# Token-conditioned channel mixing, ternary GELU FFN, fake quantization and residual add

A Trainium2 kernel in raw Bass, and a series of changes to it. Each change is traced through the code, then its result is given.

The 8192 rows of `x` go through in 16 blocks of 512 rows: a channel mix with weights gathered by `cond`, then a ternary-weight FFN with GELU, then one global quantization and the residual add. GpSimd gathers weights and reduces across partitions, the tensor engine turns the ternary weights and does the matmuls, and the scalar and vector engines evacuate PSUM, split operands into high and low FP16 parts and apply scales. The FFN outputs stay in `y` and in PSUM, block 14's by way of `yx`, until their global maximum is known. The tail then rounds each of 20 `PIECES`, adds `x` reloaded into buffers that have gone free (`xtail`), and stores from there. Semaphore counts order the engines and the DMAs throughout.

## The inputs

The reference program's inputs, by name, type and shape:

~~~text
x: float32 [128, 64, 512]
itok_B_1_198: int32 [128]
L0_cond_weights: float32 [200, 64, 64]
L0_ffn_W1: float32 [2048, 512]
L0_ffn_b1: float32 [2048]
L0_ffn_W2: float32 [512, 2048]
L0_ffn_b2: float32 [512]
~~~

## The kernel

This version passes the check below.

~~~python
import concourse.bass as bass
from concourse import mybir
from concourse.alu_op_type import AluOpType as ALU
from contextlib import ExitStack
FP32 = mybir.dt.float32
FP16 = mybir.dt.float16
I32 = mybir.dt.int32
I16 = mybir.dt.int16
ACT = mybir.ActivationFunctionType
AX = mybir.AxisListType
RMAX = bass.bass_isa.ReduceOp.max
RADD = bass.bass_isa.ReduceOp.add
P = 128
def build(nc, x, cond, wcond, W1, b1, W2, b2, out):
    B, C, T = x.shape
    S = wcond.shape[0]
    H = W1.shape[0]
    ROWS = B * C
    R = 512
    NB = ROWS // R
    RT = R // P
    KT = T // P
    HT = H // P
    WCH = 4
    HC = HT // WCH
    LOADS = 8
    HL = HT // LOADS
    THRESHOLD, QMAX, EPS = 0.05, 7.0, 1e-8
    TOP = float(2 ** 14)
    TINY = float(2.0 ** -100)
    EXPONENT = 0x7F800000
    MAGIC = 1.5 * 2 ** 23
    HB = 4
    BB = R // C
    HALF = BB // 2
    AHEAD = 6
    TURNS2 = {10: (0, 1), 11: (2, 3), 12: (4, 5), 13: (6, 7), 14: (8, 9), 15: (10, 11)}
    TURNED = sum(len(t) for t in TURNS2.values())
    DIRECT = 2
    x_v = x.rearrange("b c t -> (b c) t").rearrange("(n p) t -> p n t", p=P)
    x_cbt = x.rearrange("b c t -> c b t")
    out_v = out.rearrange("b c t -> (b c) t").rearrange("(n p) t -> p n t", p=P)
    w_rows = wcond.rearrange("s c d -> (s c) d")
    W1_v = W1.rearrange("(j p) t -> p j t", p=P)
    W2_v = W2.rearrange("(n p) h -> p n h", p=P)
    ctx = ExitStack()
    with ctx:
        def sb(name, shape, dt):
            return ctx.enter_context(nc.sbuf_tensor(name, shape, dt))
        def pb(name, shape, dt):
            return ctx.enter_context(nc.psum_tensor(name, shape, dt))
        def sem(name):
            return ctx.enter_context(nc.semaphore(name))
        NY = NB - 2
        y = sb("y", [P, NY, RT, T], FP32)
        yx = sb("yx", [P, RT, T], FP32)
        yc = sb("yc", [P, RT, T], FP32)
        wts = sb("wts", [P, 2 * KT * H + 2 * HT * R], FP16)
        T1T = wts[:, 0:KT * H].rearrange("p (k h) -> p k h", k=KT)
        T2T = wts[:, KT * H:2 * KT * H].rearrange("p (j n) -> p j n", j=HT)
        hsp = wts[:, 2 * KT * H:].rearrange("p (a j r) -> p a j r", a=2, j=HT)
        g = sb("g", [P, HB, R], FP32)
        xs = sb("xs", [P, BB, T], FP16)
        b2b = sb("b2b", [P, T], FP32)
        wg = sb("wg", [P, BB, C], FP32)
        ws = sb("ws", [P, 2, BB, C], FP16)
        condb = sb("condb", [P, B], I32)
        idx = sb("idx", [P, B], I32)
        ids = sb("ids", [P, BB], I32)
        ident = sb("ident", [P, P], FP16)
        ident2 = sb("ident2", [P, P], FP16)
        nident = sb("nident", [P, P], FP16)
        idf = sb("idf", [HT, HT], FP32)
        ones = sb("ones", [P, P], FP16)
        b1r = sb("b1r", [HT, P], FP32)
        b1t = sb("b1t", [P, HT], FP32)
        st = sb("st", [P, 128], FP32)
        ymax = sb("ymax", [P, NB * RT], FP32)
        ALL = slice(0, 2)
        CUT = {0: [(slice(m, m + 1), slice(n, n + 1)) for m in (0, 1) for n in (0, 1)],
               1: [(slice(m, m + 1), ALL) for m in (0, 1)]}
        PIECES = [(b, m, n) for b in range(NB) for m, n in CUT.get(b, [(ALL, ALL)])]
        LAST_OF = {b: i for i, (b, _, _) in enumerate(PIECES)}
        BY_VECTOR = (0, 1, 3)
        def y_of(b):
            return y[:, b, :, :] if b < NY else (yx[:, :, :], psEnd[1])[b - NY]
        def y_piece(b, m, n):
            return (y_of(b) if b < NY else psEnd[b - NY]).rearrange("p (m n) t -> p m n t", m=2)[:, m, n, :]
        def q_piece(b, m, n):
            return y_piece(b, m, n).bitcast(I16).rearrange("p m n (t w) -> p m n t w", w=2)[:, :, :, :, 0]
        def x_piece(b, m, n):
            return xtail[b][:, m, n, :]
        xd = yx[:, :, :]
        csp = yc[:, :, :].bitcast(FP16).rearrange("p r t -> p (r t)")\
            .rearrange("p (a k r) -> p a k r", a=2, k=KT)
        def f16(ap):
            return ap.bitcast(FP16).rearrange("p s r t -> p (s r t)")
        w1abs = y[:, 0:4, :, :].rearrange("p s r t -> p (s r) t")
        w1s = y[:, 4:8, :, :].rearrange("p s r t -> p (s r) t")
        w2s = y[:, 8:12, :, :].rearrange("p s r t -> p (s r t)").rearrange("p (n h) -> p n h", n=RT)
        pos1 = f16(y[:, 12:14, :, :]).rearrange("p (j t) -> p j t", j=HT)
        mask1 = hsp[:, 0, :, :]
        tern2 = f16(y[:, 0:2, :, :]).rearrange("p (n h) -> p n h", n=RT)
        neg2 = f16(y[:, 2:4, :, :]).rearrange("p (n h) -> p n h", n=RT)
        dump_v = y[:, 12, :, :].rearrange("p r t -> p (r t)")
        xdirect = [hsp[:, 1, 0:HT // 2, :].rearrange("p j r -> p (j r)").bitcast(FP32).rearrange("p (r t) -> p r t", r=RT),
                   y[:, 4, :, :]]
        wdirect = ws[:, :, :, :].rearrange("p a b d -> p (a b d)").bitcast(FP32)\
            .rearrange("p (r n) -> p r n", r=RT)
        cf = g[:, :, :]
        def place(ap):
            return ap.rearrange("p (m n t) -> p m n t", m=2, n=2)
        t1_rows = T1T.rearrange("p k h -> p (k h)").bitcast(FP32).rearrange("p (m n w t) -> p w m n t", m=2, n=2, t=T)
        rest = wts[:, KT * H:].bitcast(FP32)
        parts = rest.rearrange("p (w m n t) -> p w m n t", w=3, m=4, n=2)
        xtail = [place(xs[:, :, :].rearrange("p b t -> p (b t)").bitcast(FP32)),
                 t1_rows[:, 0, :, :, :], t1_rows[:, 1, :, :, :],
                 place(yc[:, :, :].rearrange("p r t -> p (r t)")),
                 place(yx[:, :, :].rearrange("p r t -> p (r t)")),
                 place(g[:, :, :].rearrange("p j r -> p (j r)"))]
        xtail += [parts[:, 0:2, 0, :, :], parts[:, 2, 0:2, :, :], parts[:, 0:2, 1, :, :]]
        xtail += [parts[:, 0:2, 2, :, :], parts[:, 2, 2:4, :, :], parts[:, 0:2, 3, :, :]]
        APART = (6, 8, 9, 11)
        XS = len(xtail)
        xtail += [place(y[:, b, :, :].rearrange("p r t -> p (r t)")) for b in range(NB - XS)]
        idt = xs[:, 0, 0:2 * B].bitcast(I32)
        slots = iter(range(128))
        def stat(n=1):
            s = [next(slots) for _ in range(n)]
            return st[:, s[0]:s[0] + n]
        wm1, wm2 = stat(LOADS), stat(RT)
        mx1, mx1r = stat(2), stat(2)
        mx2, mx2r = stat(), stat()
        dl1, nd1, dl2, nd2 = stat(), stat(), stat(), stat()
        rs1, rs1s, rs1r = stat(WCH), stat(), stat()
        n1, n1c, sm1, alpha1, alpha1p = stat(), stat(), stat(), stat(), stat()
        aw2, at2 = stat(RT), stat(RT)
        sum2, sum2r = stat(2), stat(2)
        xw, xwr, bxw, pxw, rxw, sxw = (stat(2) for _ in range(6))
        cinv = stat(2)
        n2c, alpha2 = stat(), stat()
        pm, ms, mr = stat(KT), stat(2), stat(2)
        bc, pc, rc, s_c = stat(), stat(), stat(), stat()
        bh, bh2, ph, rh, s_h = stat(), stat(), stat(), stat(), stat()
        ascale, yscale = stat(), stat()
        ym, ymr, qs, qi = stat(), stat(), stat(), stat()
        magp, zero, first_gelu = stat(), stat(), stat()
        ps = pb("ps", [P, HB + 4, T], FP32)
        psH = ps[:, 0:HB, :]
        psC = ps[:, HB:HB + 2, :].rearrange("p i (k r) -> p (i k) r", k=KT // 2)
        psY = ps[:, HB + 2:, :]
        psC0 = psH[:, 0:2, :].rearrange("p i (k r) -> p (i k) r", k=KT // 2)
        psN = ps[:, HB, :]
        psEnd = [ps[:, 0:HB, :], ps[:, HB:, :]]
        cond_loaded, b1_loaded, b2_loaded = sem("cond_loaded"), sem("b1_loaded"), sem("b2_loaded")
        w1_loaded = [sem(f"w1_loaded{c}") for c in range(LOADS)]
        w2_loaded = [sem(f"w2_loaded{c}") for c in range(RT)]
        w_gathered = [sem("w_gathered0"), sem("w_gathered1")]
        pool_waited = sem("pool_waited")
        pool_step, consts_made, ids_made = sem("pool_step"), sem("consts_made"), sem("ids_made")
        b1_turned, zero_made = sem("b1_turned"), sem("zero_made")
        b1_ready = sem("b1_ready")
        w1abs_made = sem("w1abs_made")
        relu_summed = sem("relu_summed")
        max1_part, max1_all = sem("max1_part"), sem("max1_all")
        max2_part, max2_all = sem("max2_part"), sem("max2_all")
        sum1_part, sum1_all = sem("sum1_part"), sem("sum1_all")
        sum2_part, sum2_all = sem("sum2_part"), sem("sum2_all")
        delta1_ready = sem("delta1_ready")
        t1_made, t2_made = sem("t1_made"), sem("t2_made")
        diagonal_cleared = sem("diagonal_cleared")
        w_turned, w_stored = sem("w_turned"), sem("w_stored")
        n1_counted, w2_counted = sem("n1_counted"), sem("w2_counted")
        n_read = sem("n_read")
        xd_loaded, xdirect_loaded = sem("xd_loaded"), sem("xdirect_loaded")
        xw_part, xw_all, xscale_ready = sem("xw_part"), sem("xw_all"), sem("xscale_ready")
        xhi_made, x_split = sem("xhi_made"), sem("x_split")
        c_made, c_copied = sem("c_made"), sem("c_copied")
        cmax_part, cmax_all = sem("cmax_part"), sem("cmax_all")
        cscale_ready, hscale_ready = sem("cscale_ready"), sem("hscale_ready")
        chi_made, c_split = sem("chi_made"), sem("c_split")
        h_summed, g_made, hhi_made, h_split = sem("h_summed"), sem("g_made"), sem("hhi_made"), sem("h_split")
        quarters_used = sem("quarters_used")
        y_moved = sem("y_moved")
        y_summed, y_stored, y_maxed = sem("y_summed"), sem("y_stored"), sem("y_maxed")
        dve_step = sem("dve_step")
        ymax_part, ymax_all, q_ready = sem("ymax_part"), sem("ymax_all"), sem("q_ready")
        xt_loaded = [sem(f"xt_loaded{b}") for b in range(NB)]
        q_rounded_vector, q_rounded, o_made = sem("q_rounded_vector"), sem("q_rounded"), sem("o_made")
        o_stored = sem("o_stored")
        block = ctx.enter_context(nc.Block())
        @block.sync
        def _(sp):
            def load_direct(b):
                sp.dma_start(xdirect[b], x_v[:, b * RT:(b + 1) * RT, :]).then_inc(xdirect_loaded, 16)
            def load_half(n, first_batch):
                for a in range(2):
                    sp.dma_start(xd[a * C:(a + 1) * C, :, :], x_cbt[:, bass.ds(first_batch, HALF), :])\
                        .then_inc(xd_loaded, 16)
            sp.dma_start(condb[:, :], cond.rearrange("(a b) -> a b", a=1).to_broadcast([P, B])).then_inc(cond_loaded, 16)
            for c in range(LOADS):
                sp.dma_start(w1s[:, c * HL:(c + 1) * HL, :], W1_v[:, c * HL:(c + 1) * HL, :]).then_inc(w1_loaded[c], 16)
            load_direct(0)
            sp.wait_ge(w_gathered[1], 16 * HALF)
            for n in range(RT):
                sp.dma_start(w2s[:, n, :], W2_v[:, n, :]).then_inc(w2_loaded[n], 16)
            load_half(0, DIRECT * BB)
            sp.wait_ge(t1_made, WCH)
            sp.wait_ge(w1abs_made, LOADS)
            load_direct(1)
            with sp.Fori(1, 2 * (NB - DIRECT)) as n:
                sp.wait_ge(x_split, n)
                load_half(n, n * HALF + DIRECT * BB)
            def transfers(b, m, n):
                cut = [slice(i, i + 1) for i in range(m.start, m.stop)] if b in APART else [m]
                return [(slice(b * RT + 2 * c.start + n.start, b * RT + 2 * (c.stop - 1) + n.stop), x_piece(b, c, n), n) for c in cut]
            def rows_of(view, rows, n):
                return view[:, rows, :].rearrange("p (m n) t -> p m n t", n=n.stop - n.start)
            def load_tail(b):
                for rows, to, n in transfers(b, ALL, ALL):
                    sp.dma_start(to, rows_of(x_v, rows, n)).then_inc(xt_loaded[b], 16)
            sp.wait_ge(c_made, 2 * NB)
            load_tail(0)
            sp.wait_ge(h_summed, NB * HT - HT // 2)
            load_tail(1)
            sp.wait_ge(h_summed, NB * HT)
            for b in range(2, 4):
                load_tail(b)
            sp.wait_ge(y_moved, 1)
            sp.wait_ge(y_maxed, (NB - 1) * RT)
            load_tail(4)
            sp.wait_ge(h_split, NB * HT)
            load_tail(5)
            sp.wait_ge(quarters_used, 1)
            load_tail(6)
            sp.wait_ge(quarters_used, 2)
            load_tail(7)
            load_tail(8)
            sp.wait_ge(quarters_used, 3)
            load_tail(9)
            sp.wait_ge(y_summed, NB * RT)
            load_tail(10)
            load_tail(11)
            stores = 0
            for i, (b, m, n) in enumerate(PIECES):
                sp.wait_ge(o_made, i + 1)
                for rows, source, cols in transfers(b, m, n):
                    sp.dma_start(rows_of(out_v, rows, cols), source).then_inc(o_stored, 16)
                    stores += 1
                if i == LAST_OF[b] and b < NB - XS:
                    load_tail(b + XS)
            sp.wait_ge(o_stored, 16 * stores)
        @block.gpsimd
        def _(pool):
            steps = [0]
            def link(ins):
                steps[0] += 1
                ins.then_inc(pool_step, 1)
                pool.wait_ge(pool_step, steps[0])
            nc.gpsimd.iota(idx[0:C, :], [[0, B]], base=0, channel_multiplier=1)
            link(nc.gpsimd.iota(idx[C:P, :], [[0, B]], base=0, channel_multiplier=1))
            pool.wait_ge(cond_loaded, 16)
            link(nc.gpsimd.tensor_scalar(idt, condb[:, :], 0.0, float(S), ALU.is_lt, ALU.mult))
            link(nc.gpsimd.tensor_tensor(idt, idt, condb[:, :], ALU.add))
            link(nc.gpsimd.tensor_scalar(idt, idt, 0.0, float(S - 1), ALU.max, ALU.min))
            link(nc.gpsimd.tensor_scalar(idt, idt, float(C), None, ALU.mult))
            link(nc.gpsimd.tensor_tensor(idx[:, :], idx[:, :], idt, ALU.add))
            def gather(b, columns, direct=False):
                nc.gpsimd.tensor_copy(ids[:, :], columns).then_inc(ids_made, 1)
                pool.wait_ge(ids_made, b + 1)
                pool.sem_inc(pool_waited, 1)
                for j in range(BB):
                    side = slice(j % 2 * C, (j % 2 + 1) * C)
                    nc.gpsimd.indirect_dma_start(
                        out=wdirect[side, j // 2, side] if direct else wg[:, j, :], out_offset=None, in_=w_rows[:, :],
                        in_offset=bass.IndirectOffsetOnAxis(ap=ids[0:C if direct else P, j:j + 1],
                                                            axis=0)).then_inc(w_gathered[j // HALF], 16)
            pool.wait_ge(diagonal_cleared, 1)
            gather(0, idx[:, 0:BB], direct=True)
            nc.gpsimd.memset(ident[:, :], 0.0)
            nc.gpsimd.memset(ident2[:, :], 0.0)
            nc.gpsimd.memset(nident[:, :], 0.0)
            nc.gpsimd.memset(idf[:, :], 0.0)
            link(nc.gpsimd.memset(ones[:, :], 1.0))
            for m, n, v in ((idf, HT, 1.0), (ident, P, 1.0), (ident2, P, 2.0), (nident, P, -1.0)):
                link(nc.gpsimd.affine_select(out=m[:, :], in_=m[:, :], compare_op=ALU.not_equal, fill=v,
                                             base=0, pattern=[[-1, n]], channel_multiplier=1))
            pool.sem_inc(consts_made, 1)
            def all_max(part, count, out_ap, in_ap, all_sem):
                pool.wait_ge(part, count)
                pool.sem_inc(pool_waited, 1)
                nc.gpsimd.partition_all_reduce(out_ap, in_ap, P, RMAX).then_inc(all_sem, 1)
            def all_max_c(b):
                all_max(cmax_part, b + 1, mr, ms, cmax_all)
            all_max(max1_part, 1, mx1r, mx1, max1_all)
            all_max_c(0)
            pool.wait_ge(sum1_part, 1)
            nc.gpsimd.partition_all_reduce(rs1r, rs1s, P, RADD).then_inc(sum1_all, 1)
            all_max(max2_part, 1, mx2r, mx2, max2_all)
            pool.wait_ge(c_made, 2)
            gather(1, idx[:, BB:2 * BB], direct=True)
            pool.wait_ge(sum2_part, 1)
            nc.gpsimd.partition_all_reduce(sum2r, sum2, P, RADD).then_inc(sum2_all, 1)
            def block_step(i, columns):
                all_max_c(i + 1)
                gather(i + 2, columns)
                for h in range(2):
                    all_max(xw_part, 2 * i + 1 + h, xwr, xw, xw_all)
            block_step(0, idx[:, 2 * BB:3 * BB])
            with pool.Fori(1, NB - 2) as i:
                pool.wait_ge(x_split, 2 * i)
                block_step(i, idx[:, bass.ds((i + 2) * BB, BB)])
            all_max_c(NB - 1)
            pool.wait_ge(ymax_part, 1)
            nc.gpsimd.partition_all_reduce(ymr, ym, P, RMAX).then_inc(ymax_all, 1)
        @block.tensor
        def _(pe):
            def condition(b, half, direct=False):
                if direct:
                    pe.wait_ge(xdirect_loaded, 16 * b + 16)
                    pe.wait_ge(w_gathered[half], 16 * HALF * (b + 1))
                else:
                    pe.wait_ge(x_split, 2 * (b - DIRECT) + half + 1)
                if not (direct and b == 0):
                    pe.wait_ge(c_copied, 2 * b + half)
                for k in range(KT):
                    tk = slice(k * P, (k + 1) * P)
                    if direct:
                        for j in range(RT // 2):
                            r = half * RT // 2 + j
                            o = (psC0 if b == 0 and half == 1 else psC)[:, k, j * P:(j + 1) * P]
                            last = nc.tensor.matmul(o, xdirect[b][:, r, tk], wdirect[:, r, :], start=True, stop=True)
                        continue
                    for j in range(HALF):
                        n = half * HALF + j
                        for a in range(2):
                            last = nc.tensor.matmul(psC[:, k, j * C:(j + 1) * C], xs[:, n, tk], ws[:, a, n, :],
                                                    start=(a == 0), stop=(a == 1))
                last.then_inc(c_made, 1)
            def first(b, j, wait_bank=True):
                if wait_bank:
                    pe.wait_ge(g_made, HT * b + j - HB + 1)
                for k in range(KT):
                    if j == 0 and k % (KT // 2) == 0:
                        pe.wait_ge(c_split, 2 * b + k // (KT // 2) + 1)
                    for a in range(2):
                        last = nc.tensor.matmul(psH[:, j % HB, :], T1T[:, k, j * P:(j + 1) * P], csp[:, a, k, :],
                                                start=(k == 0 and a == 0), stop=(k == KT - 1 and a == 1))
                last.then_inc(h_summed, 1)
            def second(b, r, wait_bank=True):
                if wait_bank:
                    pe.wait_ge(y_stored, RT * b + r - 1)
                for j in range(HT):
                    if r == 0:
                        pe.wait_ge(h_split, HT * b + j + 1)
                    for a in range(2):
                        last = nc.tensor.matmul(psY[:, r % 2, :], hsp[:, a, j, r * P:(r + 1) * P], T2T[:, j, :],
                                                start=(j == 0 and a == 0), stop=(j == HT - 1 and a == 1))
                last.then_inc(y_summed, 1)
            def count1(c):
                pe.wait_ge(t1_made, c + 1)
                for j in range(c * HC, (c + 1) * HC):
                    last = nc.tensor.matmul(psN, ones[:, :], mask1[:, j, :], start=(j == 0), stop=(j == HT - 1))
                if c == WCH - 1:
                    last.then_inc(n1_counted, 1)
            def turn(n, pieces):
                if n >= 2:
                    pe.wait_ge(w_stored, n - 1)
                for q, piece in enumerate(pieces):
                    for m, (part, factor) in enumerate(piece):
                        last = nc.tensor.matmul(psY[:, n % 2, q * P:(q + 1) * P], part, factor[:, :],
                                                start=(m == 0), stop=(m == len(piece) - 1))
                last.then_inc(w_turned, 1)
            def turn1(j):
                pe.wait_ge(t1_made, j // HC + 1)
                tk = [slice(k * P, (k + 1) * P) for k in range(KT)]
                turn(j, [((pos1[:, j, t], ident2), (mask1[:, j, t], nident)) for t in tk])
            def turn2(j):
                pe.wait_ge(t2_made, j // HC + 1)
                turn(HT + j, [((tern2[:, n, j * P:(j + 1) * P], ident),) for n in range(RT)])
            pe.wait_ge(consts_made, 1)
            pe.wait_ge(b1_loaded, 16)
            nc.tensor.transpose(psY[:, 0, 0:HT], b1r[:, :], idf[:, :]).then_inc(b1_turned, 1)
            condition(0, 0, direct=True)
            condition(0, 1, direct=True)
            pe.wait_ge(b1_ready, 1)
            pe.wait_ge(c_copied, 1)
            count1(0)
            count1(1)
            for j in range(HC):
                turn1(j)
            count1(2)
            count1(3)
            for j in range(HC, AHEAD):
                turn1(j)
            pe.wait_ge(c_copied, 2)
            for j in range(HT):
                pe.wait_ge(w_stored, j + 1)
                first(0, j, wait_bank=j >= HB)
                if AHEAD + j < HT:
                    turn1(AHEAD + j)
                for n in TURNS2.get(j, ()):
                    turn2(n)
            condition(1, 0, direct=True)
            for j in range(TURNED, HT):
                turn2(j)
            pe.wait_ge(w_stored, 2 * HT)
            def block_step(i, first_block):
                if not first_block:
                    condition(i + 1, 0)
                second(i, 0, wait_bank=not first_block)
                condition(i + 1, 1, direct=first_block)
                second(i, 1, wait_bank=not first_block)
                for r in range(2, RT):
                    second(i, r)
                for j in range(HT):
                    first(i + 1, j)
            block_step(0, True)
            with pe.Fori(1, NB - 1) as i:
                block_step(i, False)
            def last_second(r, j, last):
                for a in range(2):
                    ins = nc.tensor.matmul(psEnd[1][:, r, :], hsp[:, a, j, r * P:(r + 1) * P], T2T[:, j, :],
                                           start=(j == 0 and a == 0), stop=(last and a == 1))
                return ins
            pe.wait_ge(y_stored, RT * (NB - 1))
            pe.wait_ge(c_copied, 2 * NB)
            for j in range(3 * HT // 4):
                pe.wait_ge(h_split, HT * (NB - 1) + j + 1)
                for r in range(RT):
                    ins = last_second(r, j, False)
                if j % (HT // 4) == HT // 4 - 1:
                    ins.then_inc(quarters_used, 1)
            for r in range(RT):
                for j in range(3 * HT // 4, HT):
                    if r == 0:
                        pe.wait_ge(h_split, HT * (NB - 1) + j + 1)
                    ins = last_second(r, j, j == HT - 1)
                ins.then_inc(y_summed, 1)
        @block.scalar
        def _(act):
            act.dma_start(b1r[:, :], b1.rearrange("(j p) -> j p", p=P)).then_inc(b1_loaded, 16)
            act.dma_start(b2b[:, :], b2.rearrange("(a n) -> a n", a=1).to_broadcast([P, T])).then_inc(b2_loaded, 16)
            def copy_c(b, half, direct=False):
                act.wait_ge(c_made, 2 * b + half + 1)
                rows = slice(half * HALF * C, (half + 1) * HALF * C)
                bank = psC0 if direct and b == 0 and half == 1 else psC[:, :, :]
                nc.scalar.activation(cf[:, :, rows], bank, ACT.Copy,
                                     scale=1.0 if direct else cinv[:, half:half + 1]).then_inc(c_copied, 1)
            def high_x(n, half):
                act.wait_ge(xscale_ready, n + 1)
                js = slice(half * HALF, (half + 1) * HALF)
                nc.scalar.activation(xs[:, js, :], xd, ACT.Copy, scale=sxw[:, 0:1])
                nc.scalar.activation(ws[:, 0, js, :], wg[:, js, :], ACT.Copy, scale=sxw[:, 1:2]).then_inc(xhi_made, 1)
            def high_c(b):
                act.wait_ge(cscale_ready, b + 1)
                act.wait_ge(c_copied, 2 * b + 2)
                for k in (slice(0, KT // 2), slice(KT // 2, KT)):
                    nc.scalar.activation(csp[:, 0, k, :], cf[:, k, :], ACT.Copy, scale=s_c).then_inc(chi_made, 1)
            def gelu(b, j, wait_slot=True):
                act.wait_ge(h_summed, HT * b + j + 1)
                if wait_slot:
                    act.wait_ge(h_split, HT * b + j - HB + 1)
                nc.scalar.activation(g[:, j % HB, :], psH[:, j % HB, :], ACT.Gelu, bias=b1t[:, j:j + 1],
                                     scale=ascale).then_inc(g_made, 1)
            def high_h(b, j):
                act.wait_ge(g_made, HT * b + j + 1)
                nc.scalar.activation(hsp[:, 0, j, :], g[:, j % HB, :], ACT.Copy, scale=s_h).then_inc(hhi_made, 1)
            def hidden(b, beside):
                act.wait_ge(hscale_ready, b + 1)
                act.wait_ge(c_split, 2 * b + 2)
                for j in range(HT):
                    gelu(b, j, wait_slot=j >= HB)
                    if j:
                        high_h(b, j - 1)
                    beside(j)
                high_h(b, HT - 1)
            def store1(j):
                act.wait_ge(w_turned, j + 1)
                nc.scalar.activation(T1T[:, :, j * P:(j + 1) * P],
                                     psY[:, j % 2, :].rearrange("p (k h) -> p k h", k=KT), ACT.Copy).then_inc(w_stored, 1)
            def store2(j):
                act.wait_ge(w_turned, HT + j + 1)
                nc.scalar.activation(T2T[:, j, :], psY[:, j % 2, :], ACT.Copy).then_inc(w_stored, 1)
            act.wait_ge(zero_made, 1)
            nc.scalar.activation(first_gelu, zero, ACT.Gelu)
            for c in range(LOADS):
                act.wait_ge(w1_loaded[c], 16)
                nc.scalar.activation(w1abs[:, c * HL:(c + 1) * HL, :], w1s[:, c * HL:(c + 1) * HL, :], ACT.Abs)\
                    .then_inc(w1abs_made, 1)
            act.wait_ge(delta1_ready, 1)
            act.wait_ge(w1abs_made, LOADS)
            def relu1(c):
                dump = T2T[:, c * HC:(c + 1) * HC, :]
                nc.scalar.activation(dump, w1abs[:, c * HC:(c + 1) * HC, :], ACT.Relu, bias=nd1,
                                     accum_out=rs1[:, c:c + 1]).then_inc(relu_summed, 1)
            relu1(0)
            relu1(1)
            copy_c(0, 0, direct=True)
            copy_c(0, 1, direct=True)
            relu1(2)
            for j in range(HC):
                store1(j)
            high_c(0)
            relu1(3)
            for j in range(HC, AHEAD + 1):
                store1(j)
            act.wait_ge(relu_summed, WCH)
            def stores(j):
                if AHEAD + 1 + j < HT:
                    store1(AHEAD + 1 + j)
                for n in TURNS2.get(j, ()):
                    store2(n)
            hidden(0, stores)
            for j in range(TURNED, HT):
                store2(j)
            act.wait_ge(h_split, HT)
            copy_c(1, 0, direct=True)
            act.wait_ge(t2_made, WCH)
            for n in range(RT):
                nc.scalar.activation(neg2[:, n, :], tern2[:, n, :], ACT.Abs, accum_out=at2[:, n:n + 1])\
                    .then_inc(w2_counted, 1)
            def block_step(i, first_block=False, last=False):
                if not first_block:
                    act.wait_ge(h_split, HT * i + HT)
                    copy_c(i + 1, 0)
                copy_c(i + 1, 1, direct=first_block)
                high_c(i + 1)
                if not last:
                    high_x(2 * i, 0)
                hidden(i + 1, lambda j: high_x(2 * i + 1, 1) if j == 5 and not last else None)
            block_step(0, first_block=True)
            with act.Fori(1, NB - 2) as i:
                block_step(i)
            block_step(NB - 2, last=True)
            act.wait_ge(y_stored, RT * (NB - 1))
            nc.scalar.activation(psEnd[0], yx[:, :, :], ACT.Copy).then_inc(y_moved, 1)
            act.wait_ge(q_ready, 1)
            act.wait_ge(y_moved, 1)
            for i, piece in enumerate(PIECES):
                if i not in BY_VECTOR:
                    nc.scalar.activation(y_piece(*piece), y_piece(*piece), ACT.Identity, scale=qi, bias=magp).then_inc(q_rounded, 1)
        @block.vector
        def _(dve):
            steps = [0]
            def link(ins):
                steps[0] += 1
                ins.then_inc(dve_step, 1)
                dve.wait_ge(dve_step, steps[0])
            def bits(ap):
                return ap.bitcast(I32)
            def max_c(b, lk):
                dve.wait_ge(c_copied, 2 * b + 2)
                lk(nc.vector.tensor_reduce(pm, cf, AX.X, ALU.max, apply_absolute_value=True))
                nc.vector.tensor_reduce(ms[:, 0:1], pm, AX.X, ALU.max)
                nc.vector.tensor_reduce(ms[:, 1:2], pm, AX.X, ALU.add).then_inc(cmax_part, 1)
            def scale_c(b, lk):
                dve.wait_ge(cmax_all, b + 1)
                lk(nc.vector.tensor_scalar(bc, mr[:, 0:1], TINY, None, ALU.max))
                lk(nc.vector.tensor_scalar(bits(pc), bits(bc), EXPONENT, None, ALU.bitwise_and))
                lk(nc.vector.reciprocal(rc, pc))
                nc.vector.tensor_scalar(s_c, rc, TOP, None, ALU.mult).then_inc(cscale_ready, 1)
            def scale_h(b, lk):
                lk(nc.vector.tensor_scalar(bh, mr[:, 1:2], alpha1p, mx1r[:, 1:2], ALU.mult, ALU.add))
                lk(nc.vector.tensor_scalar(bh2, bh, TINY, None, ALU.max))
                lk(nc.vector.tensor_scalar(bits(ph), bits(bh2), EXPONENT, None, ALU.bitwise_and))
                lk(nc.vector.reciprocal(rh, ph))
                nc.vector.tensor_scalar(s_h, rh, TOP, None, ALU.mult)
                nc.vector.tensor_scalar(ascale, pc, 1.0 / TOP, alpha1, ALU.mult, ALU.mult).then_inc(hscale_ready, 1)
            def low_c(b):
                dve.wait_ge(cscale_ready, b + 1)
                for h in range(2):
                    dve.wait_ge(chi_made, 2 * b + h + 1)
                    k = slice(h * KT // 2, (h + 1) * KT // 2)
                    nc.vector.scalar_tensor_tensor(out=csp[:, 1, k, :].rearrange("p k r -> p (k r)"),
                                                   in0=cf[:, k, :].rearrange("p k r -> p (k r)"), scalar=s_c,
                                                   in1=csp[:, 0, k, :].rearrange("p k r -> p (k r)"),
                                                   op0=ALU.mult, op1=ALU.subtract).then_inc(c_split, 1)
            def low_h(b, j):
                dve.wait_ge(hhi_made, HT * b + j + 1)
                nc.vector.scalar_tensor_tensor(out=hsp[:, 1, j, :], in0=g[:, j % HB, :], scalar=s_h,
                                               in1=hsp[:, 0, j, :], op0=ALU.mult, op1=ALU.subtract).then_inc(h_split, 1)
            def store_y(b, r, tile_y, bank=None):
                dve.wait_ge(y_summed, RT * b + r + 1)
                nc.vector.scalar_tensor_tensor(out=tile_y, in0=psY[:, r % 2, :] if bank is None else bank, scalar=yscale, in1=b2b[:, :],
                                               op0=ALU.mult, op1=ALU.add).then_inc(y_stored, 1)
            def max_y(b, r, tile_y, slot, wait_last=True):
                dve.wait_ge(y_stored, RT * b + r + 1)
                if wait_last:
                    dve.wait_ge(y_maxed, RT * b + r)
                nc.vector.tensor_reduce(slot, tile_y, AX.X, ALU.max, apply_absolute_value=True).then_inc(y_maxed, 1)
            def ternary2(c):
                hc = slice(c * HC * P, (c + 1) * HC * P)
                link(nc.vector.tensor_scalar(neg2[:, :, hc], w2s[:, :, hc], nd2, None, ALU.is_lt))
                nc.vector.scalar_tensor_tensor(out=tern2[:, :, hc], in0=w2s[:, :, hc], scalar=dl2, in1=neg2[:, :, hc],
                                               op0=ALU.is_gt, op1=ALU.subtract).then_inc(t2_made, 1)
            def max_xw(n, half, b):
                dve.wait_ge(xd_loaded, 32 * n + 32)
                dve.wait_ge(w_gathered[half], 16 * HALF * b + 16 * HALF)
                js = slice(half * HALF, (half + 1) * HALF)
                nc.vector.tensor_reduce(xw[:, 0:1], xd, AX.XY, ALU.max, apply_absolute_value=True)
                nc.vector.tensor_reduce(xw[:, 1:2], wg[:, js, :], AX.XY, ALU.max, apply_absolute_value=True)\
                    .then_inc(xw_part, 1)
            def scale_xw(n, half, lk):
                dve.wait_ge(xw_all, n + 1)
                lk(nc.vector.tensor_scalar(bxw, xwr, TINY, None, ALU.max))
                lk(nc.vector.tensor_scalar(bits(pxw), bits(bxw), EXPONENT, None, ALU.bitwise_and))
                lk(nc.vector.reciprocal(rxw, pxw))
                nc.vector.tensor_scalar(sxw, rxw, TOP, None, ALU.mult).then_inc(xscale_ready, 1)
                lk(nc.vector.tensor_scalar(cinv[:, half:half + 1], pxw[:, 0:1], 1.0 / TOP, None, ALU.mult))
                lk(nc.vector.tensor_scalar(cinv[:, half:half + 1], cinv[:, half:half + 1], 1.0 / TOP, pxw[:, 1:2],
                                           ALU.mult, ALU.mult))
            def low_x(n, half):
                dve.wait_ge(xhi_made, n + 1)
                dve.wait_ge(xscale_ready, n + 1)
                js = slice(half * HALF, (half + 1) * HALF)
                def flat(ap):
                    return ap.rearrange("p b t -> p (b t)")
                low = flat(xs[C:P, js, :])
                nc.vector.scalar_tensor_tensor(out=low, in0=flat(xd[C:P, :, :]), scalar=sxw[C:P, 0:1], in1=low,
                                               op0=ALU.mult, op1=ALU.subtract)
                nc.vector.scalar_tensor_tensor(out=flat(ws[:, 1, js, :]), in0=flat(wg[:, js, :]), scalar=sxw[:, 1:2],
                                               in1=flat(ws[:, 0, js, :]), op0=ALU.mult, op1=ALU.subtract)\
                    .then_inc(x_split, 1)
            nc.vector.memset(wdirect, 0.0).then_inc(diagonal_cleared, 1)
            nc.vector.memset(magp, MAGIC)
            nc.vector.memset(zero, 0.0).then_inc(zero_made, 1)
            for c in range(LOADS):
                dve.wait_ge(w1_loaded[c], 16)
                last = nc.vector.tensor_reduce(wm1[:, c:c + 1], w1s[:, c * HL:(c + 1) * HL, :], AX.XY, ALU.max,
                                               apply_absolute_value=True)
            link(last)
            dve.wait_ge(b1_turned, 1)
            nc.vector.tensor_copy(b1t[:, :], psY[:, 0, 0:HT]).then_inc(b1_ready, 1)
            dve.wait_ge(b1_ready, 1)
            nc.vector.tensor_reduce(mx1[:, 1:2], b1t[:, :], AX.X, ALU.max, apply_absolute_value=True)
            nc.vector.tensor_reduce(mx1[:, 0:1], wm1, AX.X, ALU.max).then_inc(max1_part, 1)
            dve.wait_ge(max1_all, 1)
            nc.vector.tensor_scalar(dl1, mx1r[:, 0:1], THRESHOLD, None, ALU.mult)
            link(nc.vector.tensor_scalar(nd1, mx1r[:, 0:1], -THRESHOLD, None, ALU.mult))
            dve.sem_inc(delta1_ready, 1)
            def flat1(w, c):
                return w[:, c * HC:(c + 1) * HC, :].rearrange("p j t -> p (j t)")
            def mask_w1(c):
                nc.vector.tensor_scalar(flat1(mask1, c), flat1(w1abs, c), dl1, None, ALU.is_gt)
            def positive_w1(c):
                nc.vector.tensor_scalar(flat1(pos1, c), flat1(w1s, c), dl1, None, ALU.is_gt).then_inc(t1_made, 1)
            dve.wait_ge(w1abs_made, LOADS)
            for c in range(3):
                mask_w1(c)
                positive_w1(c)
            max_c(0, link)
            mask_w1(3)
            scale_c(0, link)
            positive_w1(3)
            low_c(0)
            def max_w2(n):
                dve.wait_ge(w2_loaded[n], 16)
                return nc.vector.tensor_reduce(wm2[:, n:n + 1], w2s[:, n, :], AX.X, ALU.max,
                                               apply_absolute_value=True)
            dve.wait_ge(relu_summed, WCH)
            nc.vector.tensor_reduce(rs1s, rs1, AX.X, ALU.add).then_inc(sum1_part, 1)
            dve.wait_ge(n1_counted, 1)
            nc.vector.tensor_reduce(n1, psN, AX.X, ALU.add).then_inc(n_read, 1)
            dve.wait_ge(n_read, 1)
            link(nc.vector.tensor_scalar(n1c, n1, 1.0, None, ALU.max))
            link(nc.vector.reciprocal(n1c, n1c))
            dve.wait_ge(sum1_all, 1)
            link(nc.vector.scalar_tensor_tensor(out=sm1, in0=n1, scalar=dl1, in1=rs1r, op0=ALU.mult, op1=ALU.add))
            link(nc.vector.tensor_scalar(alpha1, sm1, n1c, None, ALU.mult))
            link(nc.vector.tensor_scalar(alpha1p, alpha1, float(P), None, ALU.mult))
            scale_h(0, link)
            MASKS2 = (3, 6, 9, 12)
            for n in range(RT):
                last = max_w2(n)
                if n >= 2:
                    low_h(0, n - 2)
            link(last)
            nc.vector.tensor_reduce(mx2, wm2, AX.X, ALU.max).then_inc(max2_part, 1)
            low_h(0, 2)
            dve.wait_ge(max2_all, 1)
            nc.vector.tensor_scalar(dl2, mx2r, THRESHOLD, None, ALU.mult)
            link(nc.vector.tensor_scalar(nd2, mx2r, -THRESHOLD, None, ALU.mult))
            for j in range(3, HT):
                low_h(0, j)
                if j in MASKS2:
                    ternary2(MASKS2.index(j))
            dve.wait_ge(w_turned, HT)
            dve.wait_ge(t2_made, WCH)
            for n in range(RT):
                link(nc.vector.scalar_tensor_tensor(out=dump_v, in0=w2s[:, n, :], scalar=1.0, in1=tern2[:, n, :],
                                                    op0=ALU.mult, op1=ALU.mult, accum_out=aw2[:, n:n + 1]))
            nc.vector.tensor_reduce(sum2[:, 0:1], aw2, AX.X, ALU.add)
            dve.wait_ge(w2_counted, RT)
            nc.vector.tensor_reduce(sum2[:, 1:2], at2, AX.X, ALU.add).then_inc(sum2_part, 1)
            dve.wait_ge(sum2_all, 1)
            link(nc.vector.tensor_scalar(n2c, sum2r[:, 1:2], 1.0, None, ALU.max))
            link(nc.vector.reciprocal(n2c, n2c))
            link(nc.vector.tensor_scalar(alpha2, sum2r[:, 0:1], n2c, None, ALU.mult))
            link(nc.vector.tensor_scalar(yscale, ph, 1.0 / TOP, alpha2, ALU.mult, ALU.mult))
            dve.wait_ge(b2_loaded, 16)
            def block_step(i, tile_y, slot, lk, first_block, last_block=False):
                store_y(i, 0, tile_y(0))
                max_y(i, 0, tile_y(0), slot(0), wait_last=not first_block)
                max_c(i + 1, lk)
                scale_c(i + 1, lk)
                scale_h(i + 1, lk)
                store_y(i, 1, tile_y(1))
                low_c(i + 1)
                max_y(i, 1, tile_y(1), slot(1))
                if not last_block:
                    max_xw(2 * i, 0, i + 2)
                store_y(i, 2, tile_y(2))
                max_y(i, 2, tile_y(2), slot(2))
                if not last_block:
                    scale_xw(2 * i, 0, lk)
                    low_x(2 * i, 0)
                store_y(i, 3, tile_y(3))
                max_y(i, 3, tile_y(3), slot(3))
                lk(nc.vector.tensor_scalar(yscale, ph, 1.0 / TOP, alpha2, ALU.mult, ALU.mult))
                for j in range(HT):
                    low_h(i + 1, j)
                    if last_block:
                        continue
                    if j == 1:
                        max_xw(2 * i + 1, 1, i + 2)
                    if j == 3:
                        scale_xw(2 * i + 1, 1, lk)
                    if j == 6:
                        low_x(2 * i + 1, 1)
            def tiles_of(b):
                return lambda r: y_of(b)[:, r, :], lambda r: ymax[:, RT * b + r:RT * b + r + 1]
            block_step(0, *tiles_of(0), link, True)
            STEPS = 19
            start = steps[0] - STEPS
            with dve.Fori(1, NY) as i:
                done = [0]
                def lk(ins):
                    done[0] += 1
                    ins.then_inc(dve_step, 1)
                    dve.wait_ge(dve_step, STEPS * i + (start + done[0]))
                block_step(i, lambda r: y[:, bass.ds(i, 1), r, :].rearrange("p s t -> p (s t)"),
                           lambda r: ymax[:, bass.ds(RT * i + r, 1)], lk, False)
                assert done[0] == STEPS, done
            steps[0] += STEPS * (NY - 1)
            block_step(NB - 2, *tiles_of(NB - 2), link, False, last_block=True)
            tile_y, slot = tiles_of(NB - 1)
            for r in range(RT):
                store_y(NB - 1, r, tile_y(r), tile_y(r))
                max_y(NB - 1, r, tile_y(r), slot(r))
            dve.wait_ge(y_maxed, RT * NB)
            nc.vector.tensor_reduce(ym, ymax[:, :], AX.X, ALU.max).then_inc(ymax_part, 1)
            dve.wait_ge(ymax_all, 1)
            link(nc.vector.tensor_scalar(qs, ymr, 1.0 / QMAX, EPS, ALU.mult, ALU.add))
            nc.vector.reciprocal(qi, qs).then_inc(q_ready, 1)
            def rounded(i):
                nc.vector.tensor_scalar(y_piece(*PIECES[i]), y_piece(*PIECES[i]), qi, MAGIC, ALU.mult, ALU.add)\
                    .then_inc(q_rounded_vector, 1)
            def added(i):
                b = PIECES[i][0]
                if i in BY_VECTOR:
                    dve.wait_ge(q_rounded_vector, BY_VECTOR.index(i) + 1)
                else:
                    dve.wait_ge(q_rounded, i + 1 - sum(v < i for v in BY_VECTOR))
                dve.wait_ge(xt_loaded[b], 32 if b in APART else 16)
                nc.vector.scalar_tensor_tensor(out=x_piece(*PIECES[i]), in0=q_piece(*PIECES[i]), scalar=qs, in1=x_piece(*PIECES[i]),
                                               op0=ALU.mult, op1=ALU.add).then_inc(o_made, 1)
            dve.wait_ge(q_ready, 1)
            for i in range(len(PIECES)):
                if i == 0:
                    rounded(0)
                if i + 1 in BY_VECTOR:
                    rounded(i + 1)
                added(i)
_INS = ['x', 'itok_B_1_198', 'L0_cond_weights', 'L0_ffn_W1', 'L0_ffn_b1', 'L0_ffn_W2', 'L0_ffn_b2']
def kernel(**inputs):
    import numpy as _np
    import concourse.bacc as _bacc
    from concourse import mybir as _mybir
    from concourse.bass_utils import run_bass_kernel_spmd as _run
    nc = _bacc.Bacc("TRN2", target_bir_lowering=False, num_devices=1,
                    dynamic_dma_scratch_size=4096)
    arrays, args = {}, []
    for name in _INS:
        a = _np.ascontiguousarray(inputs[name])
        arrays[f"in_{name}"] = a
        args.append(nc.dram_tensor(f"in_{name}", a.shape, _mybir.dt.from_np(a.dtype), kind="ExternalInput").ap())
    out = nc.dram_tensor("out_0", arrays["in_x"].shape, FP32, kind="ExternalOutput").ap()
    build(nc, *args, out)
    r = _run(nc, [arrays], core_ids=[0])
    return r.results[0]["out_0"]
~~~

## The check

Each version is built for the chip and then run in the instruction-level simulator with its race detector on. The run must end, and the outputs must be finite and agree with the reference within bounds. A version can fail by a data race (a PSUM bank conflict among them), a semaphore race, a deadlock, NaN or inf, wrong values, a read of memory that it has not written, or a refusal by the build. The simulator fills memory that was never written with NaN and refuses most reads of bytes that still belong to an earlier tile.

## Change 1, to the kernel above

~~~diff
--- before.py
+++ after.py
@@ -82,6 +82,8 @@
         PIECES = [(b, m, n) for b in range(NB) for m, n in CUT.get(b, [(ALL, ALL)])]
         LAST_OF = {b: i for i, (b, _, _) in enumerate(PIECES)}
         BY_VECTOR = (0, 1, 3)
+        BY_SCALAR = tuple(range(7, len(PIECES), 2))
+        LEAD = 4
         def y_of(b):
             return y[:, b, :, :] if b < NY else (yx[:, :, :], psEnd[1])[b - NY]
         def y_piece(b, m, n):
@@ -90,6 +92,11 @@
             return y_piece(b, m, n).bitcast(I16).rearrange("p m n (t w) -> p m n t w", w=2)[:, :, :, :, 0]
         def x_piece(b, m, n):
             return xtail[b][:, m, n, :]
+        def transfers(b, m, n):
+            cut = [slice(i, i + 1) for i in range(m.start, m.stop)] if b in APART else [m]
+            return [(slice(b * RT + 2 * c.start + n.start, b * RT + 2 * (c.stop - 1) + n.stop), x_piece(b, c, n), n) for c in cut]
+        def rows_of(view, rows, n):
+            return view[:, rows, :].rearrange("p (m n) t -> p m n t", n=n.stop - n.start)
         xd = yx[:, :, :]
         csp = yc[:, :, :].bitcast(FP16).rearrange("p r t -> p (r t)")\
             .rearrange("p (a k r) -> p a k r", a=2, k=KT)
@@ -187,7 +194,7 @@
         ymax_part, ymax_all, q_ready = sem("ymax_part"), sem("ymax_all"), sem("q_ready")
         xt_loaded = [sem(f"xt_loaded{b}") for b in range(NB)]
         q_rounded_vector, q_rounded, o_made = sem("q_rounded_vector"), sem("q_rounded"), sem("o_made")
-        o_stored = sem("o_stored")
+        o_stored, o_stored_scalar = sem("o_stored"), sem("o_stored_scalar")
         block = ctx.enter_context(nc.Block())
         @block.sync
         def _(sp):
@@ -211,11 +218,6 @@
             with sp.Fori(1, 2 * (NB - DIRECT)) as n:
                 sp.wait_ge(x_split, n)
                 load_half(n, n * HALF + DIRECT * BB)
-            def transfers(b, m, n):
-                cut = [slice(i, i + 1) for i in range(m.start, m.stop)] if b in APART else [m]
-                return [(slice(b * RT + 2 * c.start + n.start, b * RT + 2 * (c.stop - 1) + n.stop), x_piece(b, c, n), n) for c in cut]
-            def rows_of(view, rows, n):
-                return view[:, rows, :].rearrange("p (m n) t -> p m n t", n=n.stop - n.start)
             def load_tail(b):
                 for rows, to, n in transfers(b, ALL, ALL):
                     sp.dma_start(to, rows_of(x_v, rows, n)).then_inc(xt_loaded[b], 16)
@@ -537,9 +539,22 @@
             nc.scalar.activation(psEnd[0], yx[:, :, :], ACT.Copy).then_inc(y_moved, 1)
             act.wait_ge(q_ready, 1)
             act.wait_ge(y_moved, 1)
+            stores = 0
+            def store(i):
+                act.wait_ge(o_made, i + 1)
+                for rows, source, cols in transfers(*PIECES[i]):
+                    act.dma_start(rows_of(out_v, rows, cols), source).then_inc(o_stored_scalar, 16)
             for i, piece in enumerate(PIECES):
                 if i not in BY_VECTOR:
                     nc.scalar.activation(y_piece(*piece), y_piece(*piece), ACT.Identity, scale=qi, bias=magp).then_inc(q_rounded, 1)
+                if i - LEAD in BY_SCALAR:
+                    store(i - LEAD)
+                    stores += len(transfers(*PIECES[i - LEAD]))
+            for i in range(len(PIECES) - LEAD, len(PIECES)):
+                if i in BY_SCALAR:
+                    store(i)
+                    stores += len(transfers(*PIECES[i]))
+            act.wait_ge(o_stored_scalar, 16 * stores)
         @block.vector
         def _(dve):
             steps = [0]
~~~

The change has the scalar engine issue output stores for the pieces in `BY_SCALAR`, `LEAD` pieces behind its rounding, counts them on `o_stored_scalar`, and leaves the sync engine's store loop as printed. Two things are to be checked: whether no two unordered transfers write the same rows of `out_v`, and whether each `o_made` wait in `store` can be met by rounding already issued.

`PIECES` holds 20 entries: four for block 0, two for block 1, one for each of blocks 2 to 15. `BY_SCALAR` is 7, 9, up to 19, and piece 7 is block 3. The sync loop visits all 20 and, after `sp.wait_ge(o_made, i + 1)`, issues `sp.dma_start(rows_of(out_v, rows, cols), source)`. `store(7)` waits for the same `o_made` value, 8, and issues `act.dma_start` over the same `transfers`. Both write rows 1536 to 2047 of the output. Each engine waits on its own count, `o_stored` or `o_stored_scalar`, only after its last store. The Trainium skill, "DMA: Bandwidth & Descriptors", says the two queues interleave on the same 16 engines and that a completion semaphore gives the order. These writes have none between them.

`store(7)` follows the rounding of piece 11. `added(7)` needs `q_rounded` at 7 + 1 - 3 = 5, and nine roundings have been issued, so that wait is met.

The race therefore occurs at piece 7. Both copies carry the same bytes, so a chip's output would not be harmed.

Verdict: it fails with a data race.

Result: the version failed with a data race.

~~~text
RaceCondition: Single-core race (core 0)
WRITE(out_0) without proper synchronization with prior op WRITE(out_0) that updates o_stored to 128, but this WRITE only waited on o_stored >= 0. Both are SDMA packets (numbered per (queue, engine) ring, over the whole run, in the order their producers registered them): prior is packets on HWDGE queue of SP (qSPDynamicHW) engines 0,1,2,3,4,5,6,7,8,9,10,11,12,13,14,15 (#97 on engine 0); current is packets on HWDGE queue of Activation (qActDynamicHW) engines 0,1,2,3,4,5,6,7,8,9,10,11,12,13,14,15 (#2 on engine 0): different DMA queues, and nothing but a waited semaphore orders packets across queu [cut]
[cut]
~~~

## Change 2, to the kernel above

~~~diff
--- before.py
+++ after.py
@@ -6,6 +6,7 @@
 FP16 = mybir.dt.float16
 I32 = mybir.dt.int32
 I16 = mybir.dt.int16
+FP8 = mybir.dt.float8e4
 ACT = mybir.ActivationFunctionType
 AX = mybir.AxisListType
 RMAX = bass.bass_isa.ReduceOp.max
@@ -55,10 +56,12 @@
         y = sb("y", [P, NY, RT, T], FP32)
         yx = sb("yx", [P, RT, T], FP32)
         yc = sb("yc", [P, RT, T], FP32)
-        wts = sb("wts", [P, 2 * KT * H + 2 * HT * R], FP16)
-        T1T = wts[:, 0:KT * H].rearrange("p (k h) -> p k h", k=KT)
-        T2T = wts[:, KT * H:2 * KT * H].rearrange("p (j n) -> p j n", j=HT)
-        hsp = wts[:, 2 * KT * H:].rearrange("p (a j r) -> p a j r", a=2, j=HT)
+        wts = sb("wts", [P, KT * H + 2 * HT * R], FP16)
+        T1T = wts[:, 0:KT * H // 2].bitcast(FP8).rearrange("p (k h) -> p k h", k=KT)
+        T2T = wts[:, KT * H // 2:KT * H].bitcast(FP8).rearrange("p (j n) -> p j n", j=HT)
+        hsp = wts[:, KT * H:].rearrange("p (a j r) -> p a j r", a=2, j=HT)
+        xearly = sb("xearly", [P, 2, RT, T], FP32)
+        dump1 = xearly[:, 0, :, :].bitcast(FP16).rearrange("p r t -> p (r t)").rearrange("p (j t) -> p j t", t=T)
         g = sb("g", [P, HB, R], FP32)
         xs = sb("xs", [P, BB, T], FP16)
         b2b = sb("b2b", [P, T], FP32)
@@ -110,17 +113,16 @@
         cf = g[:, :, :]
         def place(ap):
             return ap.rearrange("p (m n t) -> p m n t", m=2, n=2)
-        t1_rows = T1T.rearrange("p k h -> p (k h)").bitcast(FP32).rearrange("p (m n w t) -> p w m n t", m=2, n=2, t=T)
-        rest = wts[:, KT * H:].bitcast(FP32)
-        parts = rest.rearrange("p (w m n t) -> p w m n t", w=3, m=4, n=2)
-        xtail = [place(xs[:, :, :].rearrange("p b t -> p (b t)").bitcast(FP32)),
-                 t1_rows[:, 0, :, :, :], t1_rows[:, 1, :, :, :],
-                 place(yc[:, :, :].rearrange("p r t -> p (r t)")),
-                 place(yx[:, :, :].rearrange("p r t -> p (r t)")),
-                 place(g[:, :, :].rearrange("p j r -> p (j r)"))]
-        xtail += [parts[:, 0:2, 0, :, :], parts[:, 2, 0:2, :, :], parts[:, 0:2, 1, :, :]]
-        xtail += [parts[:, 0:2, 2, :, :], parts[:, 2, 2:4, :, :], parts[:, 0:2, 3, :, :]]
-        APART = (6, 8, 9, 11)
+        quarters = wts[:, KT * H:].bitcast(FP32).rearrange("p (a q n t) -> p q a n t", a=2, q=4, n=2)
+        xtail = [place(xs[:, :, :].rearrange("p b t -> p (b t)").bitcast(FP32))]
+        xtail += [place(xearly[:, w, :, :].rearrange("p r t -> p (r t)")) for w in range(2)]
+        xtail += [place(wts[:, 0:KT * H // 2].bitcast(FP32)),
+                  place(yc[:, :, :].rearrange("p r t -> p (r t)")),
+                  place(yx[:, :, :].rearrange("p r t -> p (r t)")),
+                  place(g[:, :, :].rearrange("p j r -> p (j r)"))]
+        xtail += [quarters[:, q, :, :, :] for q in range(4)]
+        xtail += [place(wts[:, KT * H // 2:KT * H].bitcast(FP32))]
+        APART = (7, 8, 9, 10)
         XS = len(xtail)
         xtail += [place(y[:, b, :, :].rearrange("p r t -> p (r t)")) for b in range(NB - XS)]
         idt = xs[:, 0, 0:2 * B].bitcast(I32)
@@ -220,24 +222,19 @@
                 for rows, to, n in transfers(b, ALL, ALL):
                     sp.dma_start(to, rows_of(x_v, rows, n)).then_inc(xt_loaded[b], 16)
             sp.wait_ge(c_made, 2 * NB)
-            load_tail(0)
-            sp.wait_ge(h_summed, NB * HT - HT // 2)
-            load_tail(1)
+            for b in range(3):
+                load_tail(b)
             sp.wait_ge(h_summed, NB * HT)
-            for b in range(2, 4):
+            for b in range(3, 5):
                 load_tail(b)
             sp.wait_ge(y_moved, 1)
             sp.wait_ge(y_maxed, (NB - 1) * RT)
-            load_tail(4)
+            load_tail(5)
             sp.wait_ge(h_split, NB * HT)
-            load_tail(5)
-            sp.wait_ge(quarters_used, 1)
             load_tail(6)
-            sp.wait_ge(quarters_used, 2)
-            load_tail(7)
-            load_tail(8)
-            sp.wait_ge(quarters_used, 3)
-            load_tail(9)
+            for q in range(3):
+                sp.wait_ge(quarters_used, q + 1)
+                load_tail(7 + q)
             sp.wait_ge(y_summed, NB * RT)
             load_tail(10)
             load_tail(11)
@@ -478,10 +475,11 @@
             def store1(j):
                 act.wait_ge(w_turned, j + 1)
                 nc.scalar.activation(T1T[:, :, j * P:(j + 1) * P],
-                                     psY[:, j % 2, :].rearrange("p (k h) -> p k h", k=KT), ACT.Copy).then_inc(w_stored, 1)
+                                     psY[:, j % 2, :].rearrange("p (k h) -> p k h", k=KT), ACT.Copy,
+                                     saturate=False).then_inc(w_stored, 1)
             def store2(j):
                 act.wait_ge(w_turned, HT + j + 1)
-                nc.scalar.activation(T2T[:, j, :], psY[:, j % 2, :], ACT.Copy).then_inc(w_stored, 1)
+                nc.scalar.activation(T2T[:, j, :], psY[:, j % 2, :], ACT.Copy, saturate=False).then_inc(w_stored, 1)
             act.wait_ge(zero_made, 1)
             nc.scalar.activation(first_gelu, zero, ACT.Gelu)
             for c in range(LOADS):
@@ -491,7 +489,7 @@
             act.wait_ge(delta1_ready, 1)
             act.wait_ge(w1abs_made, LOADS)
             def relu1(c):
-                dump = T2T[:, c * HC:(c + 1) * HC, :]
+                dump = dump1[:, (c % 2) * HC:(c % 2 + 1) * HC, :]
                 nc.scalar.activation(dump, w1abs[:, c * HC:(c + 1) * HC, :], ACT.Relu, bias=nd1,
                                      accum_out=rs1[:, c:c + 1]).then_inc(relu_summed, 1)
             relu1(0)
~~~

The change keeps `T1T` and `T2T` as FP8, adds `xearly`, reassigns the `xtail` buffers and their loads, and sends the `relu1` output to two alternating halves of `dump1`. Two things are to be checked: whether each `load_tail` starts only after the last use of its destination bytes, and whether `relu1` calls that share a half of `dump1` are ordered.

`load_tail(0)` to `load_tail(2)` wait for `c_made` at 32, the last matmul that reads `xs`. That matmul waited for `x_split`, which the vector engine raises only after `dve.wait_ge(relu_summed, WCH)`, so the dumps into `xearly` are over. `h_summed` at 256 ends the reads of `T1T` and `csp`. `y_moved` and `y_maxed` at 60 free `yx`, and `h_split` at 256 frees `g`. `quarters_used` and `y_summed` at 64 free `hsp` and `T2T`. The loads are ordered.

`dump1` now covers `xearly[:, 0, :, :]`: 4096 FP16 values, two parts of `HC` * 512 = 2048. The index `c % 2` gives `relu1(0)` and `relu1(2)` the same part. Between them the scalar engine waits only for `c_made` at 1 and 2, raised by `condition(0, 0, direct=True)` and its pair, which wait for loads and gathers.

`act.wait_ge(relu_summed, WCH)` comes after `relu1(3)`. The Trainium skill, "ScalarE: Activation LUTs", says back-to-back ACTIVATEs overlap, so issue order proves no completion. Two unordered writes meet: a data race. Only `accum_out` is used, so a chip would not be harmed.

Verdict: it fails with a data race.

Result: the version failed with a data race.

~~~text
RaceCondition: Single-core race (core 0)
WRITE(xearly) without proper synchronization with prior op WRITE(xearly) which is Activation instruction #12, but this WRITE is only synchronized with Activation instructions through #11.
Prior Instruction I-1777 : ACT Activation wait:S[w1abs_made]>=8 out=[dt.float16@xearly_set:[[8192, 128], [1, 2048]], dt.float32@st_set+22:[[128, 128], [1, 1]]] in=[dt.float32@y_set:[[28672, 128], [1, 2048]], dt.float32@st_set+19:[[128, 128], [1, 1]], 1, 0] func=ActivationFunctionType.Relu  update:S[relu_summed]++1
Current Instruction I-1783 : ACT Activation out=[dt.float16@xearly_set:[[8192, 128], [1, 2048]], dt.float32@st_set+24:[[128, 128], [1, 1]]] in=[dt.float32@y_set+4096:[[28672, 128], [1, 2048]], dt.float32@st_set+19:[[128, 128], [1, 1]], 1, 0] func=ActivationFunctionType.Relu  update:S[relu_summed]++1
~~~

## Change 3, to the kernel above

~~~diff
--- before.py
+++ after.py
@@ -6,6 +6,7 @@
 FP16 = mybir.dt.float16
 I32 = mybir.dt.int32
 I16 = mybir.dt.int16
+FP8 = mybir.dt.float8e4
 ACT = mybir.ActivationFunctionType
 AX = mybir.AxisListType
 RMAX = bass.bass_isa.ReduceOp.max
@@ -55,10 +56,12 @@
         y = sb("y", [P, NY, RT, T], FP32)
         yx = sb("yx", [P, RT, T], FP32)
         yc = sb("yc", [P, RT, T], FP32)
-        wts = sb("wts", [P, 2 * KT * H + 2 * HT * R], FP16)
-        T1T = wts[:, 0:KT * H].rearrange("p (k h) -> p k h", k=KT)
-        T2T = wts[:, KT * H:2 * KT * H].rearrange("p (j n) -> p j n", j=HT)
-        hsp = wts[:, 2 * KT * H:].rearrange("p (a j r) -> p a j r", a=2, j=HT)
+        wts = sb("wts", [P, KT * H + 2 * HT * R], FP16)
+        T1T = wts[:, 0:KT * H // 2].bitcast(FP8).rearrange("p (k h) -> p k h", k=KT)
+        T2T = wts[:, KT * H // 2:KT * H].bitcast(FP8).rearrange("p (j n) -> p j n", j=HT)
+        hsp = wts[:, KT * H:].rearrange("p (a j r) -> p a j r", a=2, j=HT)
+        xearly = sb("xearly", [P, 2, RT, T], FP32)
+        dump1 = xearly[:, :, :, :].bitcast(FP16).rearrange("p w r t -> p (w r t)").rearrange("p (j t) -> p j t", t=T)
         g = sb("g", [P, HB, R], FP32)
         xs = sb("xs", [P, BB, T], FP16)
         b2b = sb("b2b", [P, T], FP32)
@@ -110,17 +113,16 @@
         cf = g[:, :, :]
         def place(ap):
             return ap.rearrange("p (m n t) -> p m n t", m=2, n=2)
-        t1_rows = T1T.rearrange("p k h -> p (k h)").bitcast(FP32).rearrange("p (m n w t) -> p w m n t", m=2, n=2, t=T)
-        rest = wts[:, KT * H:].bitcast(FP32)
-        parts = rest.rearrange("p (w m n t) -> p w m n t", w=3, m=4, n=2)
-        xtail = [place(xs[:, :, :].rearrange("p b t -> p (b t)").bitcast(FP32)),
-                 t1_rows[:, 0, :, :, :], t1_rows[:, 1, :, :, :],
-                 place(yc[:, :, :].rearrange("p r t -> p (r t)")),
-                 place(yx[:, :, :].rearrange("p r t -> p (r t)")),
-                 place(g[:, :, :].rearrange("p j r -> p (j r)"))]
-        xtail += [parts[:, 0:2, 0, :, :], parts[:, 2, 0:2, :, :], parts[:, 0:2, 1, :, :]]
-        xtail += [parts[:, 0:2, 2, :, :], parts[:, 2, 2:4, :, :], parts[:, 0:2, 3, :, :]]
-        APART = (6, 8, 9, 11)
+        quarters = wts[:, KT * H:].bitcast(FP32).rearrange("p (a q n t) -> p q a n t", a=2, q=4, n=2)
+        xtail = [place(xs[:, :, :].rearrange("p b t -> p (b t)").bitcast(FP32))]
+        xtail += [place(xearly[:, w, :, :].rearrange("p r t -> p (r t)")) for w in range(2)]
+        xtail += [place(wts[:, 0:KT * H // 2].bitcast(FP32)),
+                  place(yc[:, :, :].rearrange("p r t -> p (r t)")),
+                  place(yx[:, :, :].rearrange("p r t -> p (r t)")),
+                  place(g[:, :, :].rearrange("p j r -> p (j r)"))]
+        xtail += [quarters[:, q, :, :, :] for q in range(4)]
+        xtail += [place(wts[:, KT * H // 2:KT * H].bitcast(FP32))]
+        APART = (7, 8, 9, 10)
         XS = len(xtail)
         xtail += [place(y[:, b, :, :].rearrange("p r t -> p (r t)")) for b in range(NB - XS)]
         idt = xs[:, 0, 0:2 * B].bitcast(I32)
@@ -220,24 +222,19 @@
                 for rows, to, n in transfers(b, ALL, ALL):
                     sp.dma_start(to, rows_of(x_v, rows, n)).then_inc(xt_loaded[b], 16)
             sp.wait_ge(c_made, 2 * NB)
-            load_tail(0)
-            sp.wait_ge(h_summed, NB * HT - HT // 2)
-            load_tail(1)
+            for b in range(3):
+                load_tail(b)
             sp.wait_ge(h_summed, NB * HT)
-            for b in range(2, 4):
+            for b in range(3, 5):
                 load_tail(b)
             sp.wait_ge(y_moved, 1)
             sp.wait_ge(y_maxed, (NB - 1) * RT)
-            load_tail(4)
+            load_tail(5)
             sp.wait_ge(h_split, NB * HT)
-            load_tail(5)
-            sp.wait_ge(quarters_used, 1)
             load_tail(6)
-            sp.wait_ge(quarters_used, 2)
-            load_tail(7)
-            load_tail(8)
-            sp.wait_ge(quarters_used, 3)
-            load_tail(9)
+            for q in range(3):
+                sp.wait_ge(quarters_used, q + 1)
+                load_tail(7 + q)
             sp.wait_ge(y_summed, NB * RT)
             load_tail(10)
             load_tail(11)
@@ -478,10 +475,11 @@
             def store1(j):
                 act.wait_ge(w_turned, j + 1)
                 nc.scalar.activation(T1T[:, :, j * P:(j + 1) * P],
-                                     psY[:, j % 2, :].rearrange("p (k h) -> p k h", k=KT), ACT.Copy).then_inc(w_stored, 1)
+                                     psY[:, j % 2, :].rearrange("p (k h) -> p k h", k=KT), ACT.Copy,
+                                     saturate=False).then_inc(w_stored, 1)
             def store2(j):
                 act.wait_ge(w_turned, HT + j + 1)
-                nc.scalar.activation(T2T[:, j, :], psY[:, j % 2, :], ACT.Copy).then_inc(w_stored, 1)
+                nc.scalar.activation(T2T[:, j, :], psY[:, j % 2, :], ACT.Copy, saturate=False).then_inc(w_stored, 1)
             act.wait_ge(zero_made, 1)
             nc.scalar.activation(first_gelu, zero, ACT.Gelu)
             for c in range(LOADS):
@@ -491,7 +489,7 @@
             act.wait_ge(delta1_ready, 1)
             act.wait_ge(w1abs_made, LOADS)
             def relu1(c):
-                dump = T2T[:, c * HC:(c + 1) * HC, :]
+                dump = dump1[:, c * HC:(c + 1) * HC, :]
                 nc.scalar.activation(dump, w1abs[:, c * HC:(c + 1) * HC, :], ACT.Relu, bias=nd1,
                                      accum_out=rs1[:, c:c + 1]).then_inc(relu_summed, 1)
             relu1(0)
~~~

The change keeps `T1T` and `T2T` as FP8, adds `xearly`, reassigns the `xtail` buffers and their loads, and gives each `relu1` call its own part of `dump1` across `xearly`. Two things are to be checked: whether FP8 holds every value that `store1` and `store2` write exactly, and whether each `load_tail` starts only after the last use of its destination bytes.

`turn1` sums `pos1` times `ident2` (2) and `mask1` times `nident` (-1). A weight above the threshold gives 2 - 1, one below its negative gives -1, the rest give 0. `tern2` is one comparison minus another, and `turn2` multiplies it by `ident`. `store1` and `store2` thus write only -1, 0 and 1, which FP8 holds exactly.

`load_tail(0)` to `load_tail(2)` wait for `c_made` at 32, the last matmul that reads `xs`. That matmul waited for `x_split`, raised after `dve.wait_ge(relu_summed, WCH)`, so the four dumps, 16 disjoint rows of 512 in `xearly`, are complete. `h_summed` at 256 ends reads of `T1T` and `csp`. `y_moved` and `y_maxed` at 60 free `yx`; `h_split` at 256 frees `g`.

Quarter `q` of `hsp` is rows 4q to 4q + 3 of both parts. `quarters_used` rises after j = 3, 7 and 11, and the Trainium skill, "TensorE: Matmul & The Clock Gate", says matmuls complete in program order. `y_summed` at 64 frees the last quarter and `T2T`. `XS` is still 12, so the loads of blocks 12 to 15 into `y` are unchanged. Each load follows the last reader of its destination.

Verdict: it passes the check.

Result: the version passed the check.

## Change 4, on top of change 3

~~~diff
--- before.py
+++ after.py
@@ -61,7 +61,7 @@
         T2T = wts[:, KT * H // 2:KT * H].bitcast(FP8).rearrange("p (j n) -> p j n", j=HT)
         hsp = wts[:, KT * H:].rearrange("p (a j r) -> p a j r", a=2, j=HT)
         xearly = sb("xearly", [P, 2, RT, T], FP32)
-        dump1 = xearly[:, :, :, :].bitcast(FP16).rearrange("p w r t -> p (w r t)").rearrange("p (j t) -> p j t", t=T)
+        dump1 = xearly[:, 0, :, :].bitcast(FP16).rearrange("p r t -> p (r t)").rearrange("p (j t) -> p j t", t=T)
         g = sb("g", [P, HB, R], FP32)
         xs = sb("xs", [P, BB, T], FP16)
         b2b = sb("b2b", [P, T], FP32)
@@ -413,7 +413,7 @@
                 for j in range(HT):
                     first(i + 1, j)
             block_step(0, True)
-            with pe.Fori(1, NB - 1) as i:
+            for i in range(1, NB - 1):
                 block_step(i, False)
             def last_second(r, j, last):
                 for a in range(2):
@@ -489,7 +489,7 @@
             act.wait_ge(delta1_ready, 1)
             act.wait_ge(w1abs_made, LOADS)
             def relu1(c):
-                dump = dump1[:, c * HC:(c + 1) * HC, :]
+                dump = dump1[:, (c % 2) * HC:(c % 2 + 1) * HC, :]
                 nc.scalar.activation(dump, w1abs[:, c * HC:(c + 1) * HC, :], ACT.Relu, bias=nd1,
                                      accum_out=rs1[:, c:c + 1]).then_inc(relu_summed, 1)
             relu1(0)
~~~

The change narrows `dump1` to the first half of `xearly`, so that `relu1` alternates between two parts of it, and unrolls the tensor engine's `Fori` over `block_step` into a Python loop. Two things are to be checked: whether `relu1` calls that share a part of `dump1` are ordered, and whether the unrolled loop covers the same blocks with the same semaphore counts.

`dump1` becomes `xearly[:, 0, :, :]` viewed as FP16: 4 * 512 * 2 = 4096 values, eight rows of 512. With `HC` at 4, `(c % 2) * HC` gives `relu1(0)` and `relu1(2)` rows 0 to 3, and `relu1(1)` and `relu1(3)` rows 4 to 7. The scalar engine issues `relu1(0)`, `relu1(1)`, two `copy_c` calls, then `relu1(2)`. The waits in between are `c_made` at 1 and 2. The tensor engine raises that count after `xdirect_loaded` and `w_gathered`, neither of which follows a `relu1`. `relu_summed`, which does count them, is waited for by this engine after `relu1(3)`. So `relu1(2)` may write rows that `relu1(0)` has not finished writing: a data race.

`pe.Fori(1, NB - 1)` and `range(1, NB - 1)` both run `i` from 1 to 14, with the same expressions in each wait. `c_made` still ends at 32, `h_summed` at 256.

The unrolled loop is harmless; the shared rows break the check. The sums go to `accum_out`, one column per call, so a chip's result would not be harmed.

Verdict: it fails with a data race.

Result: the version failed with a data race.

~~~text
RaceCondition: Single-core race (core 0)
WRITE(xearly) without proper synchronization with prior op WRITE(xearly) which is Activation instruction #12, but this WRITE is only synchronized with Activation instructions through #11.
Prior Instruction I-6386 : ACT Activation wait:S[w1abs_made]>=8 out=[dt.float16@xearly_set:[[8192, 128], [1, 2048]], dt.float32@st_set+22:[[128, 128], [1, 1]]] in=[dt.float32@y_set:[[28672, 128], [1, 2048]], dt.float32@st_set+19:[[128, 128], [1, 1]], 1, 0] func=ActivationFunctionType.Relu  update:S[relu_summed]++1
Current Instruction I-6392 : ACT Activation out=[dt.float16@xearly_set:[[8192, 128], [1, 2048]], dt.float32@st_set+24:[[128, 128], [1, 1]]] in=[dt.float32@y_set+4096:[[28672, 128], [1, 2048]], dt.float32@st_set+19:[[128, 128], [1, 1]], 1, 0] func=ActivationFunctionType.Relu  update:S[relu_summed]++1
~~~
